# A change to a kernel

A Trainium2 kernel in raw Bass. Each change is traced through the code before it is run; then its result is given, and at the end why.

## The inputs

From the reference program:

~~~python
kernel_name = 'mk_adj_resnorm_d1_adj_256_c655f7'
_drawn_inputs = setup_inputs
def setup_inputs(seed: int = 0):
    np.random.seed(seed)
    _w = jnp.asarray
    def _rec_inputs():
        import jax
        import jax.numpy as jnp
        _gk = jax.random.key(seed)
        x = -0.0005207 + 1.001 * jax.random.normal(jax.random.fold_in(_gk, 1), (8, 2048, 256), jnp.float32)
        _a = jax.random.bernoulli(jax.random.fold_in(_gk, 2), 0.015625, (8, 2048, 2048))
        _a = jnp.logical_or(_a, jnp.swapaxes(_a, -1, -2))
        _a = jnp.logical_or(_a, jnp.eye(2048, dtype=bool))
        adj = _a.astype(jnp.int32)
        return x, adj
    x, adj = _rec_inputs()
    def _L0_gnn_setup():
        import jax, jax.numpy as jnp
        import numpy as np
        NEG_INF = -1000000000.0
        LRELU_ALPHA = 0.2
        key = jax.random.key(seed)
        k1, k2, k3, k4, k5 = jax.random.split(key, 5)
        B, N, Din, H, F = (8, 1024, 256, 4, 64)
        X = jax.random.normal(k1, (B, N, Din), dtype=jnp.float32)
        A = jax.random.randint(k2, (B, N, N), 0, 2).astype(jnp.int32)
        W = jax.random.normal(k3, (Din, H * F), dtype=jnp.float32) * np.sqrt(2.0 / (Din + H * F))
        a_src = jax.random.normal(k4, (H, F), dtype=jnp.float32) * np.sqrt(2.0 / (1 + F))
        a_dst = jax.random.normal(k5, (H, F), dtype=jnp.float32) * np.sqrt(2.0 / (1 + F))
        return {'X': X, 'A': A, 'W': W, 'a_src': a_src, 'a_dst': a_dst}
    _L0_gnn_all = _L0_gnn_setup()
    _L0_gnn_in = {k: v for k, v in _L0_gnn_all.items() if k in ('W', 'a_src', 'a_dst', )}
    del _L0_gnn_all
    return {
        "x": x,
        "adj": adj,
        "L0_gnn_W": _L0_gnn_in["W"],
        "L0_gnn_a_src": _L0_gnn_in["a_src"],
        "L0_gnn_a_dst": _L0_gnn_in["a_dst"],
    }
def setup_inputs(seed=0):
    import zlib
    import numpy as np
    out = dict(_drawn_inputs(seed))
    spreads = {}
    factors = {}
    for name, (base, spread) in spreads.items():
        noise = np.random.default_rng([zlib.crc32(name.encode()), seed]).standard_normal(out[name].shape)
        drawn = base * np.exp(spread * noise) if base else spread * noise
        out[name] = jnp.asarray(drawn.astype(out[name].dtype))
    for name, factor in factors.items():
        out[name] = (out[name] * factor).astype(out[name].dtype)
    return out
~~~

## The kernel

This version passes the check below. Parts that the changes do not touch are left out, as marked.

~~~python
import numpy as np
import concourse.bass as bass
from concourse import mybir
from contextlib import ExitStack
F32, F16, BF16 = mybir.dt.float32, mybir.dt.float16, mybir.dt.bfloat16
F8, I32, U8 = mybir.dt.float8e4, mybir.dt.int32, mybir.dt.uint8
ALU, ACT, AX = mybir.AluOpType, mybir.ActivationFunctionType, mybir.AxisListType
ON_SCALAR = (4, 3, 3, 3)
def gat_resnorm(nc, x, adj, w, a_src, a_dst, out):
    B, N, D = x.shape
    H, F = a_src.shape
    P = 128
    NK = N // (2 * P)
    NJ = 2 * NK
    HALF = N // 2
    NI = HALF // P
    C = F + 1
    UB = 2 * H
    NCH = NK // 2
    NP = NI // 2
    DC = D // P
    WC = D + 2 * H
    SLOPE = 0.2
    ONE = 8
    BIG = float(2.0 ** 100)
    VSCALE = float(2.0 ** 14)
    TINY = float(2.0 ** -80)
    ONES = ONE * 0x01010101
# ... lines 29 to 31 left out
    s_rows = nc.dram_tensor("s_rows", (B, H, N), F32).ap()
    ctx = ExitStack()
    with ctx:
        def sb(name, shape, dt):
            return ctx.enter_context(nc.sbuf_tensor(name, shape, dt))
        def pb(name, shape, dt):
            return ctx.enter_context(nc.psum_tensor(name, shape, dt))
        def sem(name):
            return ctx.enter_context(nc.semaphore(name))
# ... lines 41 to 53 left out
        sums = sb("sums", [P, 2, 2, 2, 2 * C], F32)
        part = sb("part", [P, 2, 2, C], F32)
        row = sb("row", [P, 2, NI, C], F32)
        heads = sb("heads", [P, 2, NI, H * F], F32)
        resid = sb("resid", [P, 2, 2, D], F32)
        expo = sb("expo", [P, 2, D], F32)
# ... lines 60 to 76 left out
        w_top = small[:, 10:14]
        recip, recip_w = small[:, 14:14 + NI], small[:, 22:22 + NI]
        stats = small[:, 30:42].rearrange("p (t n) -> p t n", t=2)
        moments = small[:, 42:46].rearrange("p (t n) -> p t n", t=2)
        var_eps, rstd, minus_half = small[:, 46:48], small[:, 48:50], small[:, 50:52]
# ... lines 82 to 96 left out
        resid_loaded = [sem(f"resid_loaded{i}") for i in range(2)]
# ... lines 98 to 113 left out
        scalar_signs = sem("scalar_signs")
        vector_signs = sem("vector_signs")
        masks_made = sem("masks_made")
        sums_made = sem("sums_made")
        sums_kept = sem("sums_kept")
        sums_read = sem("sums_read")
        part_steps = sem("part_steps")
        recip_made = sem("recip_made")
        heads_made = sem("heads_made")
        values_scaled = sem("values_scaled")
        highs_made = sem("highs_made")
# ... lines 125 to 133 left out
        wtop_latched = sem("wtop_latched")
        elu_exp = sem("elu_exp")
        norm_steps = sem("norm_steps")
        rstd_made = sem("rstd_made")
        out_made = sem("out_made")
        NCONST = 9
        LEAD = 1
        VECTOR_FINISH = (0, 1, 7)
        NT = 6
        NF = 9
        NS = 7
        NADD = NJ // 2 - 1
        TOPS_AT = [(4, 0), (4, 2), (5, 0), (5, 2)]
        def wait(eng, s, value):
            if not isinstance(value, int) or value > 0:
                eng.wait_ge(s, value)
        def apart(eng):
            eng.sem_inc(waits_passed, 1)
        def batches(eng, body):
            body(0, True, False)
            with eng.Fori(1, B - 1) as b:
                body(b, False, False)
            body(B - 1, False, True)
        X_START = NI * 2 + 2
        def x_step(q):
            return 3 * q
        def x_pairs_at(k, t, later):
            return [q for q in range(NK) if x_step(q) + later == NI * k + t - X_START]
        V_START = NCH * (UB - 2) + 2
        V_BEFORE = NCH * UB - V_START
        def value_step_at(b, k, c, last):
            if k < H:
                n = NCH * (UB + k) + c - V_START
                return None if n >= 4 * H else (b, n // 4, n % 4)
            n = NCH * k + c - V_START
            return None if last or n < 0 else (b + 1, n // 4, n % 4)
        X_LOADS = [(1, 1), (1, 3), (2, 1), (2, 2), (3, 0), (3, 2), (4, 0), (4, 1)]
        def finish_heads(eng, b, k):
            half, h = k // H, k % H
            u = UB * b + k
            wait(eng, recip_made, 2 * (u + 1))
            wait(eng, out_made, 2 * (UB * b + half * H - H))
            eng.tensor_tensor(heads[:, half, :, h * F:(h + 1) * F], row[:, k % 2, :, 0:F],
                              recip_w[:, :].unsqueeze(2).to_broadcast([P, NI, F]), ALU.mult
                              ).then_inc(heads_made, 1)
            wait(eng, heads_made, u + 1)
        block = ctx.enter_context(nc.Block())
        @block.sync
        def _(sp):
            def load_x(b, q):
                wait(sp, x_turned, NK * b + q - 1)
                apart(sp)
                if q == 0:
                    wait(sp, s_stored, 16 * b)
                apart(sp)
                sp.dma_start(x_in[:, q % 2, :, :], x_pairs[b, q, :, :, :]).then_inc(x_loaded[q % 2], 16)
            def load_s(b, k):
                u = UB * b + k
                if k == 0:
                    wait(sp, s_stored, 16 * (b + 1))
                    apart(sp)
                wait(sp, scalar_signs, NCH * (u - 1))
                apart(sp)
                wait(sp, vector_signs, (4 * NCH - sum(ON_SCALAR)) * (u - 1))
                apart(sp)
                half, h = k // H, k % H
                sp.dma_start(s_bc[:, k % 2, :],
                             s_rows[b, h:h + 1, half * HALF:(half + 1) * HALF].to_broadcast([P, HALF])
                             ).then_inc(s_loaded[k % 2], 16)
            def store_s(b):
                wait(sp, s_kept, b + 1)
                apart(sp)
                sp.dma_start(s_rows[b, :, :].rearrange("h (k n) -> (h k) n", k=NK),
                             x_in[0:H * NK, 0, 0, :]).then_inc(s_stored, 16)
            def load_resid(b, k):
                wait(sp, out_stored[k % 2], 8 * (UB * b + k - k % 2))
                apart(sp)
                sp.dma_start(resid[:, k % 2, :, :], x_pairs[b, k, :, :, :]).then_inc(resid_loaded[k % 2], 16)
            def store_out(b, k):
                r = UB * b + k
                wait(sp, out_made, 2 * (r + 1))
                apart(sp)
                sp.dma_start(out_pairs[b, k, :, :, :], resid[:, k % 2, :, :]).then_inc(out_stored[k % 2], 16)
            for c in range(DC):
                sp.dma_start(w_aug[:, c, 0:D], w[c * P:(c + 1) * P, :]).then_inc(w_loaded, 16)
            for i, a in enumerate((a_src, a_dst)):
                sp.dma_start(a_bc[:, i * H * F:(i + 1) * H * F],
                             a.rearrange("(o h) f -> o (h f)", o=1).to_broadcast([P, H * F])
                             ).then_inc(w_loaded, 16)
            def load_adj(n, i):
                wait(sp, adj_coded, 2 * (n - 1) + i + 1)
                apart(sp)
                sp.dma_start(adj_in[:, i, :], adj_tiles[n, :, i * (N // 2):(i + 1) * (N // 2)]
                             ).then_inc(adj_loaded[i], 16)
            for q in range(NK):
# ... lines 229 to 237 left out
            load_adj(NI + 4, 0)
            def slot(b, k, first, last):
                if k < UB - 2:
                    load_s(b, k + 2)
                elif not last:
                    load_s(b + 1, k + 2 - UB)
                if not (first and k < 6):
                    store_out(b if k >= 6 else b - 1, (k - 6) % UB)
                if not (first and k < 4):
                    load_resid(b if k >= 4 else b - 1, (k - 4) % UB)
                for c in range(NCH):
                    n = 2 * k + NI + 4 + (c + 1) // 2
                    if not last or n < 2 * NI:
                        load_adj(2 * NI * b + n, (c + 1) % 2)
                    if not last and (k, c) in X_LOADS:
                        load_x(b + 1, X_LOADS.index((k, c)))
                if k == UB - 3 and not last:
                    store_s(b + 1)
            def body(b, first, last):
                for k in range(UB):
                    slot(b, k, first, last)
# ... lines 259 to 263 left out
            for i in range(2):
                sp.wait_ge(out_stored[i], 16 * UB * B // 2)
        @block.gpsimd
        def _(pool):
            def scale_values(b, h, i):
                g, t0 = i // 2, (i % 2) * NK
                step = 4 * (H * b + h) + i
                if i == 0:
                    wait(pool, factor_steps, NF * (b + 1))
                if i == 0 and h == 0:
                    wait(pool, mean_made, b + 1)
                wait(pool, values_made, step)
                pool.tensor_tensor(scaled[:, :, :], wh[:, t0:t0 + NK, h, :],
                                   edge_n[:, g, h, t0:t0 + NK].unsqueeze(2).to_broadcast([P, NK, C]),
                                   ALU.mult).then_inc(values_scaled, 1)
            def low_values(b, h, i):
                g, t0 = i // 2, (i % 2) * NK
                step = 4 * (H * b + h) + i
                wait(pool, highs_made, step + 1)
                pool.tensor_tensor(values[:, h, t0:t0 + NK, g, C:2 * C], scaled[:, :, :],
                                   values[:, h, t0:t0 + NK, g, 0:C], ALU.subtract).then_inc(values_made, 1)
            def share_tops(b):
                wait(pool, tops_made, NT * (b + 1))
                apart(pool)
                pool.partition_all_reduce(top_all[:, :], top[:, :], P, bass.bass_isa.ReduceOp.max
                                          ).then_inc(tops_shared, 1)
            def add_wh(b, adds):
                for i in adds:
                    a = wh[:, 0:2, :, 0:F] if i == 0 else wh_sum[:, :, :, :]
                    wait(pool, wh_kept, 2 * (NK * b + i + 2))
                    if i == 0:
                        wait(pool, values_made, 4 * H * b)
                    wait(pool, wh_added, NADD * b + i)
                    pool.tensor_tensor(wh_sum[:, :, :, :], a, wh[:, 2 * i + 2:2 * i + 4, :, 0:F],
                                       ALU.add).then_inc(wh_added, 1)
            def latch(b):
                wait(pool, exps_made, 4 * (b + 1))
                wait(pool, fold_made, b + 1)
                wait(pool, part_steps, 3 * NP * UB * b)
                apart(pool)
                pool.tensor_scalar(alpha[:, :, :, :], alpha_next[:, :, :, :], 1.0, 0.0, ALU.mult, ALU.add
                                   ).then_inc(latched, 1)
                pool.tensor_scalar(fold[:, :, :], fold_next[:, :, :], 1.0, 0.0, ALU.mult, ALU.add
                                   ).then_inc(latched, 1)
                wait(pool, latched, 2 * (b + 1))
            def epilogue(b, k, c):
# ... lines 310 to 314 left out
                if c == 0:
                    wait(pool, heads_made, UB * b + k - 1)
                wait(pool, part_steps, 3 * m)
                pool.tensor_tensor(part[:, :, :, :], s[:, :, :, 0:C], s[:, :, :, C:2 * C], ALU.add
                                   ).then_inc(sums_read, 1)
                wait(pool, sums_read, m + 1)
                al = alpha[:, :, h, t0:t0 + 2].rearrange("p g t -> p t g").unsqueeze(3)
                pool.tensor_tensor(part[:, :, :, :], part[:, :, :, :], al.to_broadcast([P, 2, 2, C]),
                                   ALU.mult).then_inc(part_steps, 1)
                wait(pool, part_steps, 3 * m + 1)
                r = row[:, k % 2, 2 * c:2 * c + 2, :]
                pool.tensor_tensor(r, part[:, :, 0, :], part[:, :, 1, :], ALU.add).then_inc(part_steps, 1)
                wait(pool, part_steps, 3 * m + 2)
                pool.tensor_tensor(r, r, fold[:, h, :].unsqueeze(1).to_broadcast([P, 2, C]), ALU.add
                                   ).then_inc(part_steps, 1)
            def inv_std(b, k):
                r = UB * b + k
                wait(pool, norm_steps, NS * (r + 1))
                pool.tensor_tensor(rstd[:, :], var_eps[:, :], minus_half[:, :], ALU.pow).then_inc(rstd_made, 1)
            for ident in (id32, id16):
                pool.memset(ident[:, :], 0.0).then_inc(consts_made, 1)
# ... lines 336 to 349 left out
            def slot(b, k, first, last):
                if k == 0:
                    latch(b)
                for c in range(NP):
                    v = value_step_at(b, k, c, last)
                    if v:
                        scale_values(*v)
                    if k == UB - 3 and c == 3 and not last:
                        share_tops(b + 1)
                    epilogue(b, k, c)
                    if v:
                        low_values(*v)
                    if c == 1 and not (first and k == 0) and k not in VECTOR_FINISH:
                        finish_heads(pool, b if k else b - 1, (k - 1) % UB)
                    if c == 2 and not (first and k < 5):
                        inv_std(b if k >= 5 else b - 1, (k - 5) % UB)
                    if not last:
                        adds = {(4, 0): (0, 1), (4, 1): (2,), (4, 2): (3,), (4, 3): (4,), (5, 1): (5,), (5, 2): (6,)}.get((k, c), ())
                        add_wh(b + 1, adds)
            def body(b, first, last):
                for k in range(UB):
                    slot(b, k, first, last)
            batches(pool, body)
            finish_heads(pool, B - 1, UB - 1)
            for k in range(3, UB):
                inv_std(B - 1, k)
        @block.scalar
        def _(act):
            def keep_xT(b, q):
                wait(act, x_turned, NK * b + q + 1)
                wait(act, wh_made, NK * b + q)
                act.activation(xT[:, :, :, :], xT_ps, ACT.Copy).then_inc(x_kept, 1)
# ... lines 382 to 394 left out
            def factor_exps(b):
                def f(n):
                    wait(act, factor_steps, NF * b + n)
                wait(act, latched, 2 * b)
                f(4)
                act.activation(edge[:, 0, :, :], shifted[:, :, :], ACT.Exp).then_inc(exps_made, 1)
                act.activation(edge[:, 1, :, :], shifted[:, :, :], ACT.Exp, scale=SLOPE).then_inc(exps_made, 1)
                f(7)
                act.activation(alpha_next[:, 0, :, :], above[:, 1, :, :], ACT.Exp, scale=1 - SLOPE
                               ).then_inc(exps_made, 1)
                act.activation(alpha_next[:, 1, :, :], above[:, 2, :, :], ACT.Exp, scale=SLOPE - 1
                               ).then_inc(exps_made, 1)
            def make_big(b):
                wait(act, wh_kept, 2 * NK * (b + 1))
                wait(act, scalar_signs, NCH * UB * b)
                act.activation(big_d[:, :, :, :], sd[:, H:2 * H, :, :], ACT.Copy, scale=BIG).then_inc(big_made, 1)
                wait(act, big_made, b + 1)
            def signs(b, k, c):
                h = k % H
                m = NCH * (UB * b + k) + c
                if c == 0:
                    wait(act, s_loaded[k % 2], 8 * (UB * b + k - k % 2) + 16)
                wait(act, masks_made, 2 * (m - 1))
                apart(act)
                for i in range(ON_SCALAR[c]):
                    kk, e = i // 2, i % 2
                    a = act.activation(sign[:, c % 2, kk, e:2 * HALF:2].bitcast(F8), s_bc[:, k % 2, :], ACT.Relu,
                                       bias=big_d[:, h, 2 * c + kk, e:e + 1], scale=BIG, saturate=False)
                a.then_inc(scalar_signs, 1)
            def keep_sums(b, k, c):
                m = NP * (UB * b + k) + c
                bank = (2 * c) % 4
                wait(act, sums_made, m + 1)
                wait(act, sums_read, m - 1)
                act.activation(sums[:, c % 2, :, :, :].rearrange("p t g n -> p t (g n)"),
                               acc[:, bank:bank + 2, 0:4 * C], ACT.Copy).then_inc(sums_kept, 1)
            def elu_part(b, k):
                half, c, r = k // H, k % H, UB * b + k
                wait(act, heads_made, UB * b + (half + 1) * H)
                wait(act, norm_steps, NS * (r - 1) + 2)
                act.activation(expo[:, :, :], heads[:, half, 2 * c:2 * c + 2, :], ACT.Exp).then_inc(elu_exp, 1)
            def high_values(b, h, i):
                g, t0 = i // 2, (i % 2) * NK
                step = 4 * (H * b + h) + i
                wait(act, values_scaled, step + 1)
                if i == 0:
                    wait(act, sums_made, NP * (UB * b - H + h + 1))
                act.activation(values[:, h, t0:t0 + NK, g, 0:C], scaled[:, :, :], ACT.Copy).then_inc(highs_made, 1)
            for q in range(NK):
                keep_xT(0, q)
                keep_wh(0, q)
            make_big(0)
            signs(0, 0, 0)
            factor_exps(0)
            for n in range(V_BEFORE):
                high_values(0, n // 4, n % 4)
                if n % 2:
                    signs(0, 0, (n + 1) // 2)
            for c in range(LEAD):
                signs(0, 1, c)
            def slot(b, k, first, last):
                for c in range(NCH):
                    if not last:
                        for t in (2 * c, 2 * c + 1):
                            for q in x_pairs_at(k, t, 4):
                                keep_wh(b + 1, q)
                            for q in x_pairs_at(k, t, 1):
                                keep_xT(b + 1, q)
                    ahead = k + 1 + (c + LEAD) // NCH
                    if ahead == UB and c + LEAD == NCH and not last:
                        make_big(b + 1)
                    if ahead < UB:
                        signs(b, ahead, (c + LEAD) % NCH)
                    elif not last:
                        signs(b + 1, ahead - UB, (c + LEAD) % NCH)
                    v = value_step_at(b, k, c, last)
                    keep_sums(b, k, c)
                    if v:
                        high_values(*v)
                    if c == 0 and k == UB - 2 and not last:
                        factor_exps(b + 1)
                    if c == 3 and not (first and k < 4):
                        elu_part(b if k >= 4 else b - 1, (k - 4) % UB)
            def body(b, first, last):
                for k in range(UB):
                    slot(b, k, first, last)
# ... lines 481 to 484 left out
        def _(dve):
            def code_adj(n, i, half):
                wait(dve, adj_loaded[half], 16 * (n + 1))
                if half == 0:
                    wait(dve, adj_turned, n - 1)
                dve.tensor_scalar(adj_code[:, i, half * (N // 2):(half + 1) * (N // 2)], adj_in[:, half, :],
                                  0.0, float(ONE - 1), ALU.is_gt, ALU.add).then_inc(adj_coded, 1)
            def keep_adj(n, g, half, t):
                wait(dve, adj_turned, n + 1)
                wait(dve, masks_made, 2 * NCH * H * (g - 1))
                dve.tensor_copy(adjT[:, half, :, 2 * t * P:2 * (t + 1) * P].bitcast(I32),
                                adj_ps[:, :, :].bitcast(I32)).then_inc(adj_kept, 1)
            def keep_s(b):
                wait(dve, s_turned, b + 1)
                wait(dve, x_turned, NK * (b + 1))
                dve.tensor_copy(sT.rearrange("p n e -> p e n"), sT_ps).then_inc(s_kept, 1)
            def tops(b, i):
                n = NJ // 4
                done = NT * b + i
                wait(dve, wh_kept, 2 * (NK * b + (i + 1) * n // 2))
                if i == 0:
                    wait(dve, tops_shared, b)
                dve.tensor_reduce(top_quarters[:, i:i + 1], wh[:, i * n:(i + 1) * n, :, 0:F], AX.XYZ, ALU.max,
                                  apply_absolute_value=True).then_inc(tops_made, 1)
                if i == 3:
                    dve.tensor_reduce(top[:, 0:H], sd[:, H:2 * H, :, :], AX.XY, ALU.max).then_inc(tops_made, 1)
                    wait(dve, tops_made, done + 2)
                    dve.tensor_reduce(top[:, H:H + 1], top_quarters, AX.X, ALU.max).then_inc(tops_made, 1)
            def factors(b):
                n = [0]
                def step(ins):
                    n[0] += 1
                    ins.then_inc(factor_steps, 1)
                    wait(dve, factor_steps, NF * b + n[0])
                s = sd[:, 0:H, :, :].rearrange("p h k e -> p h (k e)")
                d = sd[:, H:2 * H, :, :].rearrange("p h k e -> p h (k e)")
                D_bc = top_all[:, 0:H].unsqueeze(2).to_broadcast([P, H, NJ])
                wait(dve, tops_shared, b + 1)
                wait(dve, wtop_latched, b)
                step(dve.tensor_scalar(w_top[:, 0:1], top_all[:, H:H + 1], 1e-30, None, ALU.max))
                step(dve.reciprocal(w_top[:, 1:2], w_top[:, 0:1]))
                step(dve.tensor_scalar(w_top[:, 2:3], w_top[:, 1:2], VSCALE, None, ALU.mult))
                step(dve.tensor_tensor(shifted[:, :, :], d, D_bc, ALU.subtract))
                step(dve.tensor_tensor(above[:, 0, :, :], s, D_bc, ALU.add))
                step(dve.tensor_scalar(above[:, 1, :, :], above[:, 0, :, :], 0.0, None, ALU.min))
                step(dve.tensor_scalar(above[:, 2, :, :], above[:, 0, :, :], 0.0, None, ALU.max))
            def factors_end(b):
                dve.tensor_scalar(wh[:, :, :, F], ones[:, :].rearrange("p (j h) -> p j h", h=H), w_top[:, 0:1], None,
                                  ALU.mult).then_inc(factor_steps, 1)
                wait(dve, exps_made, 4 * b + 2)
                wait(dve, values_made, 4 * H * b)
                dve.tensor_scalar(edge_n[:, :, :, :], edge[:, :, :, :], w_top[:, 2:3], None, ALU.mult
                                  ).then_inc(factor_steps, 1)
            def make_fold(b):
                wait(dve, mean_made, b + 1)
                wait(dve, latched, 2 * b)
                dve.tensor_scalar(fold_next[:, :, 0:F], wh_ps[:, 1, 0:H * F].rearrange("p (h f) -> p h f", h=H),
                                  w_top[:, 1:2], None, ALU.mult).then_inc(fold_made, 1)
            def flip_d(b):
                wait(dve, vector_signs, (4 * NCH - sum(ON_SCALAR)) * UB * b)
                dve.tensor_scalar(neg_d[:, :, :, :], sd[:, H:2 * H, :, :], -1.0, None, ALU.mult
                                  ).then_inc(d_flipped, 1)
                wait(dve, d_flipped, b + 1)
            def signs(b, k, c):
                h = k % H
                m = NCH * (UB * b + k) + c
                if c == 0:
                    wait(dve, s_loaded[k % 2], 8 * (UB * b + k - k % 2) + 16)
                for i in range(ON_SCALAR[c], 4):
                    kk, e = i // 2, i % 2
                    wait(dve, masks_made, 2 * (m - 1))
                    dve.tensor_scalar(sign[:, c % 2, kk, e:2 * HALF:2], s_bc[:, k % 2, :],
                                      neg_d[:, h, 2 * c + kk, e:e + 1], float(ONE), ALU.is_gt, ALU.mult
                                      ).then_inc(vector_signs, 1)
            def masks(b, k, c):
                half, u = k // H, UB * b + k
                m = NCH * u + c
                per_unit = 4 * NCH - sum(ON_SCALAR)
                if c == 0:
                    wait(dve, adj_kept, NI * (2 * b + half + 1))
                    wait(dve, sums_made, NP * (u - 1))
                wait(dve, scalar_signs, m + 1)
                wait(dve, vector_signs, per_unit * u + sum(4 - n for n in ON_SCALAR[0:c + 1]))
                def words(t):
                    return t.rearrange("p k n -> p (k n)").bitcast(I32)
                sg = words(sign[:, c % 2, :, :])
                ad = words(adjT[:, half, 2 * c:2 * c + 2, :])
                dve.tensor_tensor(words(pos[:, k % 2, 2 * c:2 * c + 2, :]), sg, ad, ALU.bitwise_and
                                  ).then_inc(masks_made, 1)
                dve.scalar_tensor_tensor(words(neg[:, k % 2, 2 * c:2 * c + 2, :]), sg, ONES, ad,
                                         ALU.bitwise_xor, ALU.bitwise_and).then_inc(masks_made, 1)
            def make_recip(b, k):
                u = UB * b + k
                wait(dve, part_steps, 3 * NP * (u + 1))
                wait(dve, heads_made, u)
                dve.reciprocal(recip[:, :], row[:, k % 2, :, F]).then_inc(recip_made, 1)
                wait(dve, recip_made, 2 * u + 1)
                dve.tensor_scalar(recip_w[:, :], recip[:, :], w_top[:, 3:4], None, ALU.mult).then_inc(recip_made, 1)
            def latch_top(b):
                wait(dve, factor_steps, NF * b + 1)
                wait(dve, recip_made, 2 * UB * b)
                dve.tensor_copy(w_top[:, 3:4], w_top[:, 0:1]).then_inc(wtop_latched, 1)
                wait(dve, wtop_latched, b + 1)
            def norm_start(b, k):
                half, c, i, r = k // H, k % H, k % 2, UB * b + k
                n = [0]
                def step(ins):
                    n[0] += 1
                    ins.then_inc(norm_steps, 1)
                wait(dve, elu_exp, r + 1)
                wait(dve, resid_loaded[i], 8 * (UB * b + k - i) + 16)
                res = resid[:, i, :, :]
                step(dve.scalar_tensor_tensor(expo[:, :, :], expo[:, :, :], 1.0, res, ALU.min, ALU.add))
                wait(dve, norm_steps, NS * r + 1)
                step(dve.scalar_tensor_tensor(res, heads[:, half, 2 * c:2 * c + 2, :], 0.0, expo[:, :, :],
                                              ALU.max, ALU.add))
                wait(dve, norm_steps, NS * r + 2)
                for t in range(2):
                    step(dve.bn_stats(stats[:, t, :], resid[:, i, t, :]))
                wait(dve, norm_steps, NS * r + 4)
                apart(dve)
                for t in range(2):
                    step(dve.bn_aggr(moments[:, t, :], stats[:, t, :]))
                wait(dve, norm_steps, NS * r + 6)
                wait(dve, rstd_made, r)
                step(dve.tensor_scalar(var_eps[:, :], moments[:, :, 1], 1e-5, None, ALU.add))
            def norm_end(b, k):
                i, r = k % 2, UB * b + k
                wait(dve, rstd_made, r + 1)
                for t in range(2):
                    dve.tensor_scalar(resid[:, i, t, :], resid[:, i, t, :], moments[:, t, 0:1], rstd[:, t:t + 1],
                                      ALU.subtract, ALU.mult).then_inc(out_made, 1)
                wait(dve, out_made, 2 * (r + 1))
            dve.wait_ge(w_loaded, 16 * (DC + 2))
            done = 0
            for c in range(DC):
                for i in range(2):
                    wait(dve, waug_made, done)
                    dve.tensor_tensor(a_prod, w_aug[:, c, 0:D], a_bc[:, i * D:(i + 1) * D], ALU.mult
                                      ).then_inc(waug_made, 1)
                    dve.wait_ge(waug_made, done + 1)
                    dve.tensor_reduce(w_aug[:, c, D + i * H:D + (i + 1) * H],
                                      a_prod.rearrange("p (h f) -> p h f", h=H), AX.X, ALU.add
                                      ).then_inc(waug_made, 1)
                    done += 2
            for n in range(NI):
                code_adj(n, n % 2, 0)
                code_adj(n, n % 2, 1)
                if n:
                    keep_adj(n - 1, 0, 0, n - 1)
            keep_adj(NI - 1, 0, 0, NI - 1)
            keep_s(0)
            for i in range(4):
                tops(0, i)
            flip_d(0)
            factors(0)
            factors_end(0)
            make_fold(0)
            for c in range(NCH):
                n = NI + c
                if c >= 2:
                    keep_adj(n - 2, 1, 1, c - 2)
                code_adj(n, n % 2, 0)
                if c < NCH - 1:
                    code_adj(n, n % 2, 1)
                signs(0, 0, c)
                masks(0, 0, c)
            def slot(b, k, first, last):
                more = not (last and k == UB - 1)
                nb, nk = (b, k + 1) if k < UB - 1 else (b + 1, 0)
                turn = not last or k < H - 1
                code = not last or k < H - 2
                n0 = 2 * NI * b + 2 * k + NI + 2
                g = 2 * nb + nk // H + 1
                half, t0 = (nk // H + 1) % 2, 2 * (nk % H)
                if k == UB - 1 and more:
                    flip_d(nb)
                for c in range(NCH):
                    if more:
                        signs(nb, nk, c)
                        masks(nb, nk, c)
                    if c == 1 and not (first and k == 0):
                        make_recip(b if k else b - 1, (k - 1) % UB)
                        if k in VECTOR_FINISH:
                            finish_heads(dve, b if k else b - 1, (k - 1) % UB)
                    if c == 1 and k == 0:
                        latch_top(b)
                    if c == 0 and not (first and k < 6):
                        norm_end(b if k >= 6 else b - 1, (k - 6) % UB)
                    if c == 1 and turn:
                        keep_adj(n0, g, half, t0)
                    if c == 3 and turn:
                        keep_adj(n0 + 1, g, half, t0 + 1)
                    if c == 0 and turn:
                        code_adj(n0 + 1, 1, 1)
                    elif c and code:
                        code_adj(n0 + 2 + c // 3, c // 3, int(c == 2))
                    if c == 1 and not (first and k < 5):
                        norm_start(b if k >= 5 else b - 1, (k - 5) % UB)
                    if k == UB - 3 and c == 2 and not last:
                        keep_s(b + 1)
                    if (k, c) in TOPS_AT and not last:
                        tops(b + 1, TOPS_AT.index((k, c)))
                    if k == UB - 2 and not last:
                        if c == 0:
                            factors(b + 1)
                        if c == 1:
                            factors_end(b + 1)
                        if c == 2:
                            make_fold(b + 1)
            def body(b, first, last):
                for k in range(UB):
                    slot(b, k, first, last)
            batches(dve, body)
            make_recip(B - 1, UB - 1)
            norm_end(B - 1, 2)
            for k in range(3, UB):
                norm_start(B - 1, k)
                norm_end(B - 1, k)
        @block.tensor
        def _(pe):
            def turn_adj(n, i):
                wait(pe, adj_coded, 2 * (n + 1))
                wait(pe, adj_kept, n)
                for kk in range(NK):
                    t = pe.transpose(adj_ps[:, kk, :],
                                     adj_code[:, i, 2 * P * kk:2 * P * (kk + 1)].bitcast(BF16), id16[:, :])
                t.then_inc(adj_turned, 1)
            def turn_x(b, q):
                wait(pe, x_loaded[q % 2], 16 * (NK // 2 * b + q // 2 + 1))
                wait(pe, x_kept, NK * b + q)
                for e in range(2):
                    for c in range(DC):
                        t = pe.transpose(xT_ps[:, e, c, :], x_in[:, q % 2, e, c * P:(c + 1) * P], id32[:, :])
                t.then_inc(x_turned, 1)
            def project(b, q):
                wait(pe, x_kept, NK * b + q + 1)
                wait(pe, wh_kept, 2 * (NK * b + q))
                if q == 0:
                    wait(pe, fold_made, b)
                for e in range(2):
                    for c in range(DC):
                        t = pe.matmul(wh_ps[:, e, 0:WC], xT[:, e, c, :], w_aug[:, c, :],
                                      start=(c == 0), stop=(c == DC - 1))
                t.then_inc(wh_made, 1)
            def turn_s(b):
                wait(pe, wh_kept, 2 * NK * (b + 1))
                for e in range(2):
                    t = pe.transpose(sT_ps[:, e, :], sd[:, 0:H, :, e].rearrange("p h k -> p (h k)"), id32[:, :])
                t.then_inc(s_turned, 1)
            def mean(b):
                wait(pe, wh_added, NADD * (b + 1))
                for t in range(2):
                    m = pe.matmul(wh_ps[:, 1, 0:H * F], mean_w[:, :], wh_sum[:, t, :, :].rearrange("p h f -> p (h f)"),
                                  start=(t == 0), stop=(t == 1))
                m.then_inc(mean_made, 1)
            def row_tile(b, k, t):
                h = k % H
                m = NP * (UB * b + k) + t // 2
                if t == 0:
                    wait(pe, masks_made, 2 * NCH * (UB * b + k + 1))
                    wait(pe, values_made, 4 * (H * b + h + 1))
                if t % 2 == 0:
# ... lines 748 to 765 left out
            for n in range(NI, NI + 2):
                turn_adj(n, n % 2)
            def slot(b, k, first, last):
                for t in range(NI):
                    if not last:
                        for q in x_pairs_at(k, t, 3):
                            project(b + 1, q)
                        for q in x_pairs_at(k, t, 0):
                            turn_x(b + 1, q)
                    if t == 5 and k == UB - 3 and not last:
                        turn_s(b + 1)
                    if t == 1 and k == UB - 2 and not last:
                        mean(b + 1)
                    row_tile(b, k, t)
                    if t in (2, 5) and (not last or k < H - 1):
                        n = 2 * NI * b + 2 * k + NI + 2 + (t == 5)
                        turn_adj(n, int(t == 5))
            def body(b, first, last):
                for k in range(UB):
                    slot(b, k, first, last)
            batches(pe, body)
_INS = ['x', 'adj', 'L0_gnn_W', 'L0_gnn_a_src', 'L0_gnn_a_dst']
def kernel(**inputs):
# ... lines 789 to 794 left out
    for name in _INS:
        a = _np.ascontiguousarray(inputs[name])
        arrays[f"in_{name}_dram"] = a
        args.append(nc.dram_tensor(f"in_{name}_dram", a.shape, _mybir.dt.from_np(a.dtype), kind="ExternalInput").ap())
    shape = inputs['x'].shape
    args.append(nc.dram_tensor("out_0_dram", shape, _mybir.dt.float32, kind="ExternalOutput").ap())
# ... lines 801 to 804 left out
~~~

## The check

Each version is built for the chip and then run in the instruction-level simulator with its race detector on. The run must end, and the outputs must be finite and agree with the reference within bounds. A version can fail by a data race, a semaphore race, a deadlock, NaN or inf, wrong values, a read of memory that it has not written, or a refusal by the build. The simulator fills memory that was never written with NaN and refuses most reads of bytes that still belong to an earlier tile.

## Change 1, to the kernel above

~~~diff
--- before.py
+++ after.py
@@ -5,7 +5,7 @@
 F32, F16, BF16 = mybir.dt.float32, mybir.dt.float16, mybir.dt.bfloat16
 F8, I32, U8 = mybir.dt.float8e4, mybir.dt.int32, mybir.dt.uint8
 ALU, ACT, AX = mybir.AluOpType, mybir.ActivationFunctionType, mybir.AxisListType
-ON_SCALAR = (4, 3, 3, 3)
+ON_SCALAR = 8 * ((3, 3, 3, 4),)
 def gat_resnorm(nc, x, adj, w, a_src, a_dst, out):
     B, N, D = x.shape
     H, F = a_src.shape
@@ -149,6 +149,10 @@
                 eng.wait_ge(s, value)
         def apart(eng):
             eng.sem_inc(waits_passed, 1)
+        def vector_comparisons(b, k, chunks=0):
+            of_unit = [4 * NCH - sum(n) for n in ON_SCALAR]
+            count = sum(of_unit) * b + sum(of_unit[0:k]) + sum(4 - n for n in ON_SCALAR[k][0:chunks])
+            return count if k >= 0 else sum(of_unit) * b - of_unit[k]
         def batches(eng, body):
             body(0, True, False)
             with eng.Fori(1, B - 1) as b:
@@ -194,7 +198,7 @@
                     apart(sp)
                 wait(sp, scalar_signs, NCH * (u - 1))
                 apart(sp)
-                wait(sp, vector_signs, (4 * NCH - sum(ON_SCALAR)) * (u - 1))
+                wait(sp, vector_signs, vector_comparisons(b, k - 1))
                 apart(sp)
                 half, h = k // H, k % H
                 sp.dma_start(s_bc[:, k % 2, :],
@@ -361,7 +365,7 @@
                         low_values(*v)
                     if c == 1 and not (first and k == 0) and k not in VECTOR_FINISH:
                         finish_heads(pool, b if k else b - 1, (k - 1) % UB)
-                    if c == 2 and not (first and k < 5):
+                    if c == 3 and not (first and k < 5):
                         inv_std(b if k >= 5 else b - 1, (k - 5) % UB)
                     if not last:
                         adds = {(4, 0): (0, 1), (4, 1): (2,), (4, 2): (3,), (4, 3): (4,), (5, 1): (5,), (5, 2): (6,)}.get((k, c), ())
@@ -416,7 +420,7 @@
                     wait(act, s_loaded[k % 2], 8 * (UB * b + k - k % 2) + 16)
                 wait(act, masks_made, 2 * (m - 1))
                 apart(act)
-                for i in range(ON_SCALAR[c]):
+                for i in range(ON_SCALAR[k][c]):
                     kk, e = i // 2, i % 2
                     a = act.activation(sign[:, c % 2, kk, e:2 * HALF:2].bitcast(F8), s_bc[:, k % 2, :], ACT.Relu,
                                        bias=big_d[:, h, 2 * c + kk, e:e + 1], scale=BIG, saturate=False)
@@ -541,7 +545,7 @@
                 dve.tensor_scalar(fold_next[:, :, 0:F], wh_ps[:, 1, 0:H * F].rearrange("p (h f) -> p h f", h=H),
                                   w_top[:, 1:2], None, ALU.mult).then_inc(fold_made, 1)
             def flip_d(b):
-                wait(dve, vector_signs, (4 * NCH - sum(ON_SCALAR)) * UB * b)
+                wait(dve, vector_signs, vector_comparisons(b, 0))
                 dve.tensor_scalar(neg_d[:, :, :, :], sd[:, H:2 * H, :, :], -1.0, None, ALU.mult
                                   ).then_inc(d_flipped, 1)
                 wait(dve, d_flipped, b + 1)
@@ -550,7 +554,7 @@
                 m = NCH * (UB * b + k) + c
                 if c == 0:
                     wait(dve, s_loaded[k % 2], 8 * (UB * b + k - k % 2) + 16)
-                for i in range(ON_SCALAR[c], 4):
+                for i in range(ON_SCALAR[k][c], 4):
                     kk, e = i // 2, i % 2
                     wait(dve, masks_made, 2 * (m - 1))
                     dve.tensor_scalar(sign[:, c % 2, kk, e:2 * HALF:2], s_bc[:, k % 2, :],
@@ -559,12 +563,11 @@
             def masks(b, k, c):
                 half, u = k // H, UB * b + k
                 m = NCH * u + c
-                per_unit = 4 * NCH - sum(ON_SCALAR)
                 if c == 0:
                     wait(dve, adj_kept, NI * (2 * b + half + 1))
                     wait(dve, sums_made, NP * (u - 1))
                 wait(dve, scalar_signs, m + 1)
-                wait(dve, vector_signs, per_unit * u + sum(4 - n for n in ON_SCALAR[0:c + 1]))
+                wait(dve, vector_signs, vector_comparisons(b, k, c + 1))
                 def words(t):
                     return t.rearrange("p k n -> p (k n)").bitcast(I32)
                 sg = words(sign[:, c % 2, :, :])
@@ -573,41 +576,47 @@
                                   ).then_inc(masks_made, 1)
                 dve.scalar_tensor_tensor(words(neg[:, k % 2, 2 * c:2 * c + 2, :]), sg, ONES, ad,
                                          ALU.bitwise_xor, ALU.bitwise_and).then_inc(masks_made, 1)
-            def make_recip(b, k):
+            def make_recip(b, k, i):
                 u = UB * b + k
-                wait(dve, part_steps, 3 * NP * (u + 1))
-                wait(dve, heads_made, u)
-                dve.reciprocal(recip[:, :], row[:, k % 2, :, F]).then_inc(recip_made, 1)
-                wait(dve, recip_made, 2 * u + 1)
-                dve.tensor_scalar(recip_w[:, :], recip[:, :], w_top[:, 3:4], None, ALU.mult).then_inc(recip_made, 1)
+                if i == 0:
+                    wait(dve, part_steps, 3 * NP * (u + 1))
+                    wait(dve, heads_made, u)
+                    dve.reciprocal(recip[:, :], row[:, k % 2, :, F]).then_inc(recip_made, 1)
+                else:
+                    wait(dve, recip_made, 2 * u + 1)
+                    dve.tensor_scalar(recip_w[:, :], recip[:, :], w_top[:, 3:4], None, ALU.mult
+                                      ).then_inc(recip_made, 1)
             def latch_top(b):
                 wait(dve, factor_steps, NF * b + 1)
                 wait(dve, recip_made, 2 * UB * b)
                 dve.tensor_copy(w_top[:, 3:4], w_top[:, 0:1]).then_inc(wtop_latched, 1)
                 wait(dve, wtop_latched, b + 1)
-            def norm_start(b, k):
+            def norm_start(b, k, part):
                 half, c, i, r = k // H, k % H, k % 2, UB * b + k
-                n = [0]
-                def step(ins):
-                    n[0] += 1
-                    ins.then_inc(norm_steps, 1)
-                wait(dve, elu_exp, r + 1)
-                wait(dve, resid_loaded[i], 8 * (UB * b + k - i) + 16)
                 res = resid[:, i, :, :]
-                step(dve.scalar_tensor_tensor(expo[:, :, :], expo[:, :, :], 1.0, res, ALU.min, ALU.add))
-                wait(dve, norm_steps, NS * r + 1)
-                step(dve.scalar_tensor_tensor(res, heads[:, half, 2 * c:2 * c + 2, :], 0.0, expo[:, :, :],
-                                              ALU.max, ALU.add))
-                wait(dve, norm_steps, NS * r + 2)
-                for t in range(2):
-                    step(dve.bn_stats(stats[:, t, :], resid[:, i, t, :]))
-                wait(dve, norm_steps, NS * r + 4)
-                apart(dve)
-                for t in range(2):
-                    step(dve.bn_aggr(moments[:, t, :], stats[:, t, :]))
-                wait(dve, norm_steps, NS * r + 6)
-                wait(dve, rstd_made, r)
-                step(dve.tensor_scalar(var_eps[:, :], moments[:, :, 1], 1e-5, None, ALU.add))
+                if part == 0:
+                    wait(dve, elu_exp, r + 1)
+                    wait(dve, resid_loaded[i], 8 * (UB * b + k - i) + 16)
+                    dve.scalar_tensor_tensor(expo[:, :, :], expo[:, :, :], 1.0, res, ALU.min, ALU.add
+                                             ).then_inc(norm_steps, 1)
+                elif part == 1:
+                    wait(dve, norm_steps, NS * r + 1)
+                    dve.scalar_tensor_tensor(res, heads[:, half, 2 * c:2 * c + 2, :], 0.0, expo[:, :, :],
+                                             ALU.max, ALU.add).then_inc(norm_steps, 1)
+                elif part == 2:
+                    wait(dve, norm_steps, NS * r + 2)
+                    for t in range(2):
+                        dve.bn_stats(stats[:, t, :], resid[:, i, t, :]).then_inc(norm_steps, 1)
+                elif part == 3:
+                    wait(dve, norm_steps, NS * r + 4)
+                    apart(dve)
+                    for t in range(2):
+                        dve.bn_aggr(moments[:, t, :], stats[:, t, :]).then_inc(norm_steps, 1)
+                else:
+                    wait(dve, norm_steps, NS * r + 6)
+                    wait(dve, rstd_made, r)
+                    dve.tensor_scalar(var_eps[:, :], moments[:, :, 1], 1e-5, None, ALU.add
+                                      ).then_inc(norm_steps, 1)
             def norm_end(b, k):
                 i, r = k % 2, UB * b + k
                 wait(dve, rstd_made, r + 1)
@@ -640,6 +649,7 @@
             factors(0)
             factors_end(0)
             make_fold(0)
+            signs(0, 0, 0)
             for c in range(NCH):
                 n = NI + c
                 if c >= 2:
@@ -647,8 +657,8 @@
                 code_adj(n, n % 2, 0)
                 if c < NCH - 1:
                     code_adj(n, n % 2, 1)
-                signs(0, 0, c)
                 masks(0, 0, c)
+                signs(0, (c + 1) // NCH, (c + 1) % NCH)
             def slot(b, k, first, last):
                 more = not (last and k == UB - 1)
                 nb, nk = (b, k + 1) if k < UB - 1 else (b + 1, 0)
@@ -657,30 +667,46 @@
                 n0 = 2 * NI * b + 2 * k + NI + 2
                 g = 2 * nb + nk // H + 1
                 half, t0 = (nk // H + 1) % 2, 2 * (nk % H)
-                if k == UB - 1 and more:
-                    flip_d(nb)
                 for c in range(NCH):
                     if more:
-                        signs(nb, nk, c)
                         masks(nb, nk, c)
-                    if c == 1 and not (first and k == 0):
-                        make_recip(b if k else b - 1, (k - 1) % UB)
-                        if k in VECTOR_FINISH:
-                            finish_heads(dve, b if k else b - 1, (k - 1) % UB)
+                        if c < NCH - 1:
+                            signs(nb, nk, c + 1)
+                        elif k < UB - 2:
+                            signs(b, k + 2, 0)
+                        elif k == UB - 2 and not last:
+                            flip_d(b + 1)
+                            signs(b + 1, 0, 0)
+                        elif k == UB - 1:
+                            signs(b + 1, 1, 0)
+                    if c == 0 and not (first and k < 6):
+                        norm_end(b if k >= 6 else b - 1, (k - 6) % UB)
+                    recips = c == 1 and not (first and k == 0)
+                    before = (b if k else b - 1, (k - 1) % UB)
+                    norms = c in (1, 2) and not (first and k < 5)
+                    piece = (b if k >= 5 else b - 1, (k - 5) % UB)
+                    if recips:
+                        make_recip(*before, 0)
+                    if norms:
+                        norm_start(*piece, 0 if c == 1 else 3)
+                    if recips:
+                        make_recip(*before, 1)
+                    if c == 1 and turn:
+                        keep_adj(n0, g, half, t0)
                     if c == 1 and k == 0:
                         latch_top(b)
-                    if c == 0 and not (first and k < 6):
-                        norm_end(b if k >= 6 else b - 1, (k - 6) % UB)
-                    if c == 1 and turn:
-                        keep_adj(n0, g, half, t0)
+                    if norms and c == 1:
+                        norm_start(*piece, 1)
+                    if recips and k in VECTOR_FINISH:
+                        finish_heads(dve, *before)
                     if c == 3 and turn:
                         keep_adj(n0 + 1, g, half, t0 + 1)
                     if c == 0 and turn:
                         code_adj(n0 + 1, 1, 1)
                     elif c and code:
                         code_adj(n0 + 2 + c // 3, c // 3, int(c == 2))
-                    if c == 1 and not (first and k < 5):
-                        norm_start(b if k >= 5 else b - 1, (k - 5) % UB)
+                    if norms:
+                        norm_start(*piece, 2 if c == 1 else 4)
                     if k == UB - 3 and c == 2 and not last:
                         keep_s(b + 1)
                     if (k, c) in TOPS_AT and not last:
@@ -696,10 +722,12 @@
                 for k in range(UB):
                     slot(b, k, first, last)
             batches(dve, body)
-            make_recip(B - 1, UB - 1)
+            for i in range(2):
+                make_recip(B - 1, UB - 1, i)
             norm_end(B - 1, 2)
             for k in range(3, UB):
-                norm_start(B - 1, k)
+                for part in range(5):
+                    norm_start(B - 1, k, part)
                 norm_end(B - 1, k)
         @block.tensor
         def _(pe):
~~~

### Trace

1. The hunks in order.
 - `ON_SCALAR` becomes eight tuples `(3, 3, 3, 4)`: the split of `sign` writes between ScalarE and VectorE.
 - `vector_comparisons` is new: targets for `vector_signs`.
 - `load_s`, `flip_d` and `masks` take targets from it; both `signs` index `ON_SCALAR[k][c]`.
 - `inv_std` on GpSimd moves from c == 2 to c == 3 (`var_eps`, `rstd`).
 - `make_recip` is cut in two (`recip`, `recip_w`, `recip_made`), `norm_start` in five (`expo`, `resid`, `stats`, `moments`, `var_eps`, `norm_steps`).
 - The VectorE prologue issues `signs` one chunk ahead (`sign`, `s_bc`).
 - The VectorE slot does likewise, moves `flip_d` to k = 6 (`neg_d`), and reorders recip, norm, `keep_adj`, `latch_top`, `finish_heads`.
 - The VectorE tail loops over the parts.

2. Counts. UB = 8, H = 4, NCH = NP = 4, NK = NI = 8. `4 * NCH - sum(n)` is 16 - 13 = 3 per unit, 24 per batch. `vector_comparisons(b, k, c + 1)` gives 24b + 3k + (1, 2, 3, 3), and VectorE issues 1, 1, 1, 0 compares for c = 0..3, so `masks` waits for exactly its own chunk. `load_s(b, 0)` passes k - 1 = -1: the result is 24b - 3, the old 3(8b - 1); at b = 0 it is -3 and no wait is issued. k = 1 gives 24b, and `flip_d(b)` also 24b. The formulas agree.

3. Can the buffer `sign` be overwritten too early by the lead? After `masks(m)` comes `signs` for m + 1, whose wait is `masks_made` ≥ 2m: both mask instructions of m - 1, the last readers of that half, are complete. For c = 3 the VectorE loop is empty and ScalarE writes all four planes. ScalarE waits `masks_made, 2 * (m - 1)`, and masks m - 2 had waited for VectorE's write of plane i = 3. Write after write is ordered both ways.

4. Which chunk is issued where? The prologue issues (0,0,0), then masks c with signs c + 1, ending in `signs(0, 1, 0)`. Slot (0,0) does masks (0,1,0) and signs (0,1,1), and at c = 3 signs (0,2,0). A middle slot k = 5 ends with `signs(b, 7, 0)`; k = 6 with `flip_d(b + 1)` and `signs(b + 1, 0, 0)`; k = 7 with `signs(b + 1, 1, 0)`. In the last batch k = 6 issues none and k = 7 fails `if more`. Each chunk appears once, in order.

5. Is `neg_d` rewritten while batch b still needs it? At k = 6, c = 3 the last batch-b compare is (7, 2), already issued at c = 1; the wait for 24(b + 1) covers its completion. `sd` of b + 1 is whole, because `tops(b + 1, 3)` at (5, 2) waited for `wh_kept` to count all eight pairs. `d_flipped` separates write from read.

6. Does the earlier read of `s_bc` deadlock? Slot k, c = 3 now needs `load_s(b, k + 2)`, the first item of SP's slot k. That waits for signs of unit k: VectorE issued them by slot k - 2 and slot k - 1, ScalarE by its slot k - 1, c = 2. SP's slot k - 1 ends with a `load_adj` waiting for VectorE's `code_adj` at slot k - 1, c = 3, before the new wait in program order. At k = 6, `load_s(b + 1, 0)` needs `store_s`, which needs `keep_s` at (5, 2). SP's x loads wait on `x_turned`: q = 7 in slot 4 needs turn 5, PE position 33 = (4, 1), whose masks belong to VectorE slot 3. No cycle appears.

7. The prologue is less visible. `signs(0, 0, 0)` now comes before `code_adj(8, …)`; earlier it came after. If SP queued `load_s(0, 0)` behind `load_adj(9, 0)`, which waits `adj_coded` ≥ 17, there would be a cycle. That part of SP is left out (lines 229 to 237). The printed VectorE lines show `keep_s(0)` ahead of the new wait, and `load_adj(8, 0)` needs only 15, already coded. No printed line gives a cycle; this stays a residual risk.

8. `make_recip` halves. The second half waits `recip_made` ≥ 2u + 1, as before. The first overwrites `recip` only after `heads_made` ≥ u, and finishing unit u - 1 had waited for 2u. `latch_top` comes after the second half, so `recip_w` of the previous batch uses the old `w_top[:, 3:4]`, and its wait for 16b covers that read.

9. Does putting `norm_start` part 0 between the halves block anyone? It waits for `elu_exp` of piece k - 5, issued by ScalarE at slot k - 1, c = 3. At k = 1 the piece is 4, needing heads of unit 7, finished on VectorE in slot 0. At k = 0 the piece is 3, needing only the first half's heads. At k = 5 it is piece 0, needing unit 3's heads, from GpSimd's slot 4, c = 1. All earlier.

10. The five parts keep every wait, NS·r + 1, + 2, + 4, + 6 and `rstd_made` ≥ r among them. Increments sum to 1 + 1 + 2 + 2 + 1 = 7 = NS. The Trainium skill's VectorE page warns that the pipeline drain does not make a same-engine read after write safe; each dependent pair here still has its semaphore. `elu_part` of r waits NS(r - 1) + 2, reached at c = 1, so `expo` is free before ScalarE's c = 3.

11. `moments` is rewritten at c = 2 after `norm_end` at c = 0 waited out its reads through `out_made`. `var_eps` is rewritten after `rstd_made` ≥ r.

12. `inv_std` at c = 3 waits 7(r + 1), met by VectorE's c = 2 of the same slot. VectorE up to that point needs GpSimd only through earlier slots' epilogues, and `norm_end` wants `rstd_made` one slot later. `rstd` cannot be overwritten under its reader, because part 4 follows `norm_end`'s wait.

13. `finish_heads` on VectorE now follows `keep_adj`, hence PE's (k, 2). GpSimd's `epilogue(b, 1, 0)` waits `heads_made` ≥ 8b, supplied by VectorE slot 0, c = 1. PE (0, 2) belongs to pair 1 of unit 0, and draining the earlier sums needs epilogues of unit 7 or earlier, none of which waits for that head. The acc-bank waits lie in `row_tile`, which is partly left out. `heads` reuse needs `out_made` 2(8b - 4) at unit 0, met by `norm_end` at slot 1, c = 0.

14. Names. The tail's `for part in range(5)` makes `part` local to VectorE's function; only GpSimd's function uses the tensor `part`, through its own closure. Tail: both recip halves precede GpSimd's `finish_heads(B - 1, 7)`, `norm_end(B - 1, 2)` meets `inv_std` of slot 7, and pieces 3 to 7 alternate with GpSimd's loop.

15. Weighing: no fault found. Operands, engines and space are unchanged. The riskiest new access is the early compare of `s_bc` for unit k + 2, closed by `load_s(b, k + 2)` being first in SP's slot k and by `wait(dve, s_loaded[k % 2], …)`. The unseen SP prologue is the main doubt. The forecast is a pass.

Verdict before the run: it passes the check (chance of passing: 88 in 100).

### Result

The version passed the check.

## Why change 1 passed

A near version deadlocked:

~~~text
DeadlockException: Deadlock detected!
simulate(): machine quiescent with 22 timeline(s) still parked — deadlock:
  Core 0: DVE waits for an instruction of its own.
  The program has branches, so an instruction said to be still to come may never run.
  Core 0: DVE is stuck at I-5211 (TensorCopy, kernel.py:592): recip_made (Sem133) is 15 and must be >= 16. DVE I-
~~~

From that version to this one:

~~~diff
--- before.py
+++ after.py
@@ -690,10 +690,10 @@
                     if norms:
                         norm_start(*piece, 0 if c == 1 else 3)
-                    if c == 1 and k == 0:
-                        latch_top(b)
                     if recips:
                         make_recip(*before, 1)
                     if c == 1 and turn:
                         keep_adj(n0, g, half, t0)
+                    if c == 1 and k == 0:
+                        latch_top(b)
                     if norms and c == 1:
                         norm_start(*piece, 1)
~~~

The change could most easily have broken at the top of a batch, in the VectorE slot k = 0, c = 1. `make_recip` is now two calls, and `latch_top(b)` waits `wait(dve, recip_made, 2 * UB * b)`, which is 16 at b = 1. In batch 0 slots 1 to 7 add 2 × 7 = 14. In slot 0 of batch 1 the first half for unit 7 makes 15, and the second half, `make_recip(*before, 1)`, supplies the 16th.

In this version that call stands before `latch_top(b)`, so the increment is already issued on the same queue. The near version called `latch_top(b)` between the halves. Its message shows this: "DVE waits for an instruction of its own", the TensorCopy stuck with `recip_made` at 15 against 16. That copy matches `dve.tensor_copy(w_top[:, 3:4], w_top[:, 0:1])`. At b = 0 the target is 0 and `wait` emits nothing, so the first batch cannot hang there.

The kernel before the change was protected because one `make_recip` call issued both increments before `latch_top(b)`. The deciding rule follows from the code and the message: an in-order engine cannot pass a wait whose increment it issues later. A run of either version on a chip: not run.

The trace in hindsight. The forecast was right. Step 8 decided it, with "`latch_top` comes after the second half" and its wait for 16b; it used this for the old `w_top[:, 3:4]` value and did not ask whether the wait could be met if the order differed.

Step 12 is false in "VectorE up to that point needs GpSimd only through earlier slots' epilogues": `norm_end` waits `rstd_made` from `inv_std`, `factors` waits `tops_shared` from `share_tops`, and `factors_end` waits `values_made` from `low_values`. These come from earlier slots, so its conclusion stands.

Step 15 is false in "Operands, engines and space are unchanged": with `ON_SCALAR` going from `(4, 3, 3, 3)` to `(3, 3, 3, 4)`, plane i = 3 of chunk 0 moves from ScalarE to VectorE and plane i = 3 of chunk 3 moves from VectorE to ScalarE. The counts of step 2 and the ordering of step 3 cover that move, so the forecast does not suffer.

Step 7 rested on the left-out SP prologue and step 13 partly on `row_tile`; the pass settles both doubts for the simulator.

To carry over. When a helper that raises a semaphore twice is split and other calls are placed between its halves, check every same-engine wait for the full count against the new issue order, at the first loop trip where the target is above zero.
